# Layer-normed cross-attention with output projection, then a normed feed-forward, eight batches

A Trainium2 kernel in raw Bass, and a series of changes to it. Each change is traced through the code, then its result is given.

The kernel handles eight batches, each as a turn of 64 units; a prologue prepares batch 0, turns 0, 1, 6 and 7 are unrolled, and turns 2 to 5 run in a `Fori`. PE forms the projections, the scores twice (`nat` for row maxima, `st` for the exponentials), the weighted sums and the product of the two feed-forward matrices, with most operands split into a `hi` and a `lo` part and three products summed. ACT computes exponentials and `hi` parts, DVE row maxima and `lo` parts, Pool the inverse roots, `v` stacking and divisions, and SP the DMAs. Work for the previous and next batch is interleaved at fixed unit numbers, and the PSUM banks in `misc` are reused among these jobs. Order between engines comes from counting semaphores, whose thresholds are mostly linear in the batch number.

## The inputs

The reference program's inputs, by name, type and shape:

~~~text
x: float32 [8, 512, 256]
ctx_1024: float32 [8, 512, 256]
L0_xattn_Wq: float32 [256, 256]
L0_xattn_bq: float32 [256]
L0_xattn_Wk: float32 [256, 256]
L0_xattn_bk: float32 [256]
L0_xattn_Wv: float32 [256, 256]
L0_xattn_bv: float32 [256]
L0_xattn_Wo: float32 [256, 256]
L0_xattn_bo: float32 [256]
L0_ffn_W1: float32 [8, 1024, 256]
L0_ffn_b1: float32 [8, 1024]
L0_ffn_W2: float32 [8, 256, 1024]
L0_ffn_b2: float32 [8, 256]
~~~

## The kernel

This version passes the check below. Parts that the changes do not touch are left out, as marked.

~~~python
from contextlib import ExitStack
import concourse.bass as bass
from concourse import mybir
F32 = mybir.dt.float32
F32R = mybir.dt.float32r
ALU = mybir.AluOpType
ACT = mybir.ActivationFunctionType
AX = mybir.AxisListType
P = 128
B = 8
S = 512
D = 256
H = 16
HD = D // H
INTER = 1024
C = S // P
F = D // P
OC = INTER // P
QUADS = H // 4
UNITS = QUADS * 16
LEAD = 28
FIRST_LEAD = 22
EPS = 1e-5
SCALE = float(HD) ** -0.5
SLOTS = ((0, 0), (1, 0), (0, 1), (1, 1))
ZROW, MROW = 64, 96
KN, KS = MROW, MROW + 2
NATS = 3
LAST = B - 1
B2_STEPS = 11
WQ, WK, WV, WO = range(4)
ATTN_SPLIT = 56
QK_ORDER = ((1, 0), (1, 1), (0, 0), (0, 1))
QK_UNITS = (8, 9, 15, 16, 17, 19, 20, 21)
QK_BANKS = (0, 1, 0, 1)
FIRST_ORDER = ((1, 0), (0, 0), (1, 1), (0, 1))
FIRST_BANKS = (0, 4, 1, 5)
W21_UNITS = ((29, 31, 32, 33, 34, 35, 36, 37), (51, 53, 55, 57, 59, 60, 61, 63))
Z_UNITS = (43, 45, 47, 49)
HALF_UNITS = (10, 17, 20, 22)
LAST_WO_UNITS, LAST_WO_BANKS = (59, 60, 61, 63), (4, 5, 6, 1)
LAST_SUMS_BANK, LAST_INV_BANK = 2, 3
LAST_YT_BANKS = (4, 5)
LAST_Z_BANKS = (0, 3, 7, 2)
def xattn_ffn(nc, x, ctxT, wqT, bq, wkT, bk, wvT, bv, woT, bo, w1, b1, w2T, b2, out):
    with ExitStack() as stack:
        def sb(name, shape, dt=F32):
            return stack.enter_context(nc.sbuf_tensor(name, shape, dt))
        def pb(name):
            return stack.enter_context(nc.psum_tensor(name, [P, S], F32))
        def sem(name):
            return stack.enter_context(nc.semaphore(name))
# ... lines 53 to 105 left out
        inv_dram = nc.dram_tensor("inv_dram", (4, 2, S), F32, kind="Internal").ap()
# ... lines 107 to 191 left out
        def nat_of(n):
            return nat_bank[n % NATS if n < UNITS - 1 else 1]
# ... lines 194 to 200 left out
        CONSTS_QK = 4 * 16
        CONSTS = 4 * 16
        def wait(eng, s, value):
            if not (isinstance(value, int) and value <= 0):
                eng.wait_ge(s, value)
        def wait_apart(eng, s, value):
            wait(eng, s, value)
            if not isinstance(value, int):
                eng.sem_inc(passed[eng.engine], 1)
        def turns(eng, turn):
            turn(0, False, True, True)
            turn(1, True, True, True)
            with eng.Fori(2, B - 2) as b:
                turn(b, True, True, True)
            turn(B - 2, True, True, False)
            turn(B - 1, True, False, False)
        block = stack.enter_context(nc.Block())
        @block.sync
        def _(sp):
            def load_x(b):
                sp.dma_start(x_in[:, :, :], x[b].rearrange("(p c) d -> p c d", c=C)).then_inc(x_loaded, 16)
            def load_ctx(b):
                sp.dma_start(ctx_in[:, :, :], ctxT[b].rearrange("f p s -> p f s")).then_inc(ctx_loaded, 16)
            def load_y(b):
                wait_apart(sp, stored, 32 * b)
                sp.dma_start(y[:, :, :], x[b].rearrange("(p c) d -> p c d", c=C)).then_inc(y_loaded, 16)
            def load_ffn(b):
                sp.dma_start(w1_in[:, :, :], w1[b].rearrange("(p o) d -> p o d", o=OC)).then_inc(ffn_loaded, 16)
                sp.dma_start(w2_in[:, :, :], w2T[b].rearrange("(p o) d -> p o d", o=OC)).then_inc(ffn_loaded, 16)
                sp.dma_start(b1_in[:, :], b1[b].rearrange("(p o) -> p o", o=OC)).then_inc(ffn_loaded, 16)
                sp.dma_start(b2_in[:, :], b2[b].rearrange("(a d) -> a d", a=1)).then_inc(ffn_loaded, 16)
            def stack_quad(b, g, blocks_done=(3, 4)):
                wait_apart(sp, lo_ready, 4 * b + blocks_done[g // 2])
                wait_apart(sp, st_done, UNITS * (b - 1) + 16 * g + 16)
                rows = slice(64 * (g % 2), 64 * (g % 2) + 64)
                for s, halves in enumerate(SLOTS):
                    for which, dst in ((0, qs), (1, ks)):
                        src = (hi, lo)[halves[which]]
                        sp.dma_start(dst[16 * s:16 * s + 16, 4 * g:4 * g + 4, :].bitcast(F32),
                                     src[rows, which, g // 2, :].bitcast(F32)).then_inc(stacked[g], 16)
            def store_max(b, g):
                wait_apart(sp, max_ready, 4 * b + g + 1)
                wait_apart(sp, st_done, UNITS * (b - 1) + 16 * g + 16)
                for r, src in enumerate((max_hi, max_lo)):
                    dst = qs[MROW + r:MROW + r + 1, 4 * g:4 * g + 4, :].bitcast(F32)
                    sp.dma_start(dst.rearrange("a h (c t) -> a (h c) t", c=C),
                                 src[:, :].bitcast(F32)).then_inc(max_rows, 16)
            def store_out(b, half):
                wait_apart(sp, out_ready, 2 * b + half + 1)
                sp.dma_start(out[b].rearrange("(p c) d -> p c d", c=C)[:, 2 * half:2 * half + 2, :],
                             y[:, 2 * half:2 * half + 2, :]).then_inc(stored, 16)
            def gather_sums(b, pair):
                n = 2 * b + pair
                wait_apart(sp, even_out, n + 1)
                wait_apart(sp, odd_copied, n + 1)
                wait_apart(sp, recip_ready, n)
                sp.dma_start(sums[0:64, :], even_sum[16:P:32, :]).then_inc(sums_in, 16)
                sp.dma_start(sums[64:P, :], odd_sum[0:P:32, :]).then_inc(sums_in, 16)
            def save_inverse(b, pair):
                n = 2 * b + pair
                wait_apart(sp, recip_ready, n + 1)
                wait_apart(sp, inv_ready, 16 * n)
                for t in range(2):
                    sp.dma_start(inv_dram[:, t, :].rearrange("j (k i) -> j k i", i=32),
                                 inv_small[64 * t:64 * t + 64, :]).then_inc(inv_saved, 16)
            def spread_inverse(b, pair):
                n = 2 * b + pair
                wait_apart(sp, inv_saved, 32 * n + 32)
                wait_apart(sp, attn_ready, n)
                sp.dma_start(inv_sum[:, :],
                             inv_dram.rearrange("j t s -> (j t) s").unsqueeze(1).to_broadcast([8, HD, S]))\
                    .then_inc(inv_ready, 16)
            def turn(b, post, prep, load):
                if post:
                    gather_sums(b - 1, 1)
                    stack_quad(b, 3)
                store_max(b, 1)
                if post:
                    save_inverse(b - 1, 1)
                    spread_inverse(b - 1, 1)
                    wait_apart(sp, w21_done, 2 * b)
                    wait_apart(sp, b2_part_ready, b)
                    load_ffn(b)
                if prep:
                    stack_quad(b + 1, 0)
                store_max(b, 2)
                if load:
                    wait_apart(sp, norm_ready[0], 4 * (b + 2))
                    load_x(b + 2)
                    wait_apart(sp, v_done, 2 * (b + 2))
                    wait_apart(sp, qk_done, 4 * (b + 2))
                    load_ctx(b + 2)
                if prep:
                    stack_quad(b + 1, 1)
                gather_sums(b, 0)
                store_max(b, 3)
                if post:
                    store_out(b - 1, 0)
                    store_out(b - 1, 1)
                save_inverse(b, 0)
                spread_inverse(b, 0)
                load_y(b)
                if prep:
                    stack_quad(b + 1, 2)
                    store_max(b + 1, 0)
            def load_w(which, src, done):
                sp.dma_start(w_in[:, which], src.rearrange("(f p) d -> p f d", p=P)).then_inc(done, 16)
            load_x(0)
            load_ctx(0)
            load_w(WK, wkT, const_qk)
# ... lines 311 to 318 left out
            for g in range(QUADS):
                if g == 2:
                    sp.wait_ge(norm_ready[0], 4)
                    load_x(1)
                    sp.wait_ge(v_done, 2)
                    sp.wait_ge(qk_done, 4)
                    load_ctx(1)
                if g == 3:
                    store_max(0, 0)
                stack_quad(0, g, (2, 4))
            turns(sp, turn)
            store_out(LAST, 0)
            store_out(LAST, 1)
            sp.wait_ge(stored, 32 * B)
        @block.tensor
        def _(pe):
            mm = nc.tensor.matmul
            def nat(b, n):
                g, j, c = n // 16, n % 16 // 4, n % 4
                h = 4 * g + j
                if n % 16 == 0:
                    wait(pe, stacked[g], 128 * (b + 1))
                wait(pe, max_done, UNITS * b + {0: -3, 1: 0, 2: -1, UNITS - 1: n - 1}.get(n, n - 2))
                mm(nat_of(n)[:, :], qs[0:KN, h, c * P:(c + 1) * P], ks[0:KN, h, :],
                   start=True, stop=True).then_inc(nat_done, 1)
            def st(b, u):
                g, kc, j = u // 16, u % 16 // 4, u % 4
                h = 4 * g + j
                if u % 16 == 0:
                    wait(pe, max_rows, 32 * (4 * b + g + 1))
                wait(pe, exp_done, UNITS * b + u - 1)
                mm(st_bank[u % 2][:, :], ks[0:KS, h, kc * P:(kc + 1) * P], qs[0:KS, h, :],
                   start=True, stop=True).then_inc(st_done, 1)
            def pv(b, n):
                g, kc = n // 4, n % 4
                if kc == 0:
                    wait(pe, v_stacked, 4 * b + g + 1)
                    pair = 2 * b + g // 2
                    if g % 2:
                        wait(pe, even_out, pair + 1)
                    else:
                        wait(pe, odd_out, pair)
                wait(pe, exp_done, UNITS * b + 4 * n + 4)
                for j in range(4):
                    last = mm(pv_bank[32 * j:32 * j + 32, :], vs[:, kc, 4 * g + j, :],
                              probs[n % 2][:, j, :], start=(kc == 0), stop=(kc == 3),
                              tile_position=(0, 32 * j), skip_group_check=True)
                last.then_inc(pv_done, 1)
            def product(dst, left, right, start=True, stop=True):
                for n, (i, j) in enumerate(((0, 0), (1, 0), (0, 1))):
                    last = mm(dst, left[i], right[j], start=start and n == 0, stop=stop and n == 2)
                return last
            def halves(pair, *index):
                return [t[index] for t in pair]
            ALL = slice(None)
# ... lines 374 to 378 left out
            def xT(b, f, bank):
                wait(pe, norm_ready[0], 4 * b + 4)
                transposeT(bank, f, xT_done)
            def yT(b, f, bank):
                wait(pe, norm_ready[1], 4 * b + 4)
                transposeT(bank, f, yT_done)
            def maxT(b, g, bank):
                wait(pe, max_done, UNITS * b + 16 * g + 16)
                nc.tensor.transpose(misc[bank][0:16, 0:P], neg_max[:, g % 2, :],
                                    ident[:, :]).then_inc(maxT_done, 1)
            def qk(b, i, bank, f, order=QK_ORDER):
                which, m = order[i]
                src, w = ((normedT_hi, normedT_lo), WQ) if which == 0 else ((ctx_hi, ctx_lo), WK)
                last = product(misc[bank][:, :], halves((w_hi, w_lo), ALL, w, f, slice(m * P, (m + 1) * P)),
                               halves(src, ALL, f, ALL), start=(f == 0), stop=(f == F - 1))
                if f == F - 1:
                    last.then_inc(qk_done, 1)
            def v(b, c, bank):
                if c == 0:
                    wait(pe, ctx_ready, b + 1)
                for f in range(F):
                    last = product(misc[bank][:, (c % 2) * D:(c % 2 + 1) * D],
                                   halves((ctx_hi, ctx_lo), ALL, f, slice(c * P, (c + 1) * P)),
                                   halves((w_hi, w_lo), ALL, WV, f, ALL), start=(f == 0), stop=(f == F - 1))
                if c % 2:
                    last.then_inc(v_done, 1)
            def wo_part(dst, c, f):
                return product(dst, halves((attnT_hi, attnT_lo), ALL, f, slice(c * P, (c + 1) * P)),
                               halves((w_hi, w_lo), ALL, WO, f, ALL), start=(f == 0), stop=(f == F - 1))
            def wo_(b, c, bank):
                if c == 0:
                    wait(pe, attn_ready, 2 * b + 2)
                for f in range(F):
                    last = wo_part(misc[bank][:, (c % 2) * D:(c % 2 + 1) * D], c, f)
                if c % 2:
                    last.then_inc(wo_done, 1)
            def b2sum(b, bank):
                wait(pe, b2_part_ready, b + 1)
                mm(misc[bank][:, 0:D], ones[:, :], b2_part[:, 0, :], start=True, stop=True).then_inc(b2_done, 1)
            def z_part(dst, c, f, start):
                return product(dst, halves((normedT_hi, normedT_lo), ALL, f, slice(c * P, (c + 1) * P)),
                               halves((w21_hi, w21_lo), ALL, f, ALL), start=start, stop=(f == F - 1))
# ... lines 421 to 428 left out
            def w21_part(b, n, bank):
                f, o = n // OC, n % OC
                if n == 0:
                    wait(pe, ffn_loaded, 64 * (b + 1))
                last = mm(misc[bank][:, 0:D], w1_in[:, o, f * P:(f + 1) * P], w2_in[:, o, :],
                          start=(o == 0), stop=(o == OC - 1))
                if o == OC - 1:
                    last.then_inc(w21_done, 1)
            def jobs(b, u, post, prep):
# ... lines 438 to 471 left out
                if post:
                    if u == 24:
                        wait(pe, lo_ready, 4 * b + 8 if prep else 0)
                        wait(pe, max_ready, 4 * b + 2)
                    if u in (24, 25):
# ... lines 477 to 487 left out
                        wait(pe, y_ready, 2 * b - 1)
                    w21_part(b, n, 1)
                if post:
                    if u == 36:
                        wait(pe, b2_ready, b)
                        yT(b - 1, 0, 0)
                    if u == 40:
                        wait(pe, w21_first, b + 1)
                        yT(b - 1, 1, 1)
                if u == 39:
                    wait(pe, yT_ready, 2 * b - 1 if post else 0)
                    wait(pe, max_ready, 4 * b + 3)
                    maxT(b, 3, 0)
                if post and u in Z_UNITS:
                    c = Z_UNITS.index(u)
                    if c == 0:
                        wait(pe, max_ready, 4 * b + 4)
                    z(b - 1, c, c // 2)
                if u in W21_UNITS[1]:
                    n = W21_UNITS[1].index(u)
                    if n == 0:
                        wait(pe, out_ready, 2 * b - 1 if post else 0)
                        wait(pe, max_ready, 4 * b + 4)
                    w21_part(b, OC + n, 0)
                if not prep and u in LAST_WO_UNITS:
                    c = LAST_WO_UNITS.index(u)
                    if c == 0:
                        wait(pe, attn_ready, 2 * b + 1)
                        wait(pe, max_done, UNITS * B)
                        wait(pe, out_ready, 2 * b)
                    wo_part(misc[LAST_WO_BANKS[c]][:, 0:D], c, 0)
                if u == 54 and prep:
                    wait(pe, out_ready, 2 * b if post else 0)
                    wait(pe, w21_first, b + 1)
                    maxT(b + 1, 0, 1)
            def turn(b, post, prep, load):
                for u in range(UNITS):
                    st(b, u)
                    for row, n in nats_of(b, u, post, prep):
                        nat(row, n)
                    if u % 4 == 2:
                        if u > 4:
                            pv(b, u // 4 - 1)
                        elif post:
                            pv(b - 1, 15)
                    jobs(b, u, post, prep)
            pe.wait_ge(ctx_ready, 1)
            pe.wait_ge(w_ready, 1)
            for i in (0,):
                for f in range(F):
                    qk(0, i, FIRST_BANKS[i], f, FIRST_ORDER)
            pe.wait_ge(pool_set, 3)
            xT(0, 0, 2)
            xT(0, 1, 3)
            pe.wait_ge(xT_ready, 2)
            pe.wait_ge(w_ready, 2)
            for i in (1, 2, 3):
                for f in range(F):
                    qk(0, i, FIRST_BANKS[i], f, FIRST_ORDER)
            pe.wait_ge(w_ready, 4)
            for c in range(C):
                v(0, c, 6 + c // 2)
            pe.wait_ge(lo_ready, 4)
            for n in range(OC):
                w21_part(0, n, 1)
            pe.wait_ge(rows_set, 2)
            pe.wait_ge(dve_set, 6)
            pe.wait_ge(v_ready, 2)
            for n in range(FIRST_LEAD):
                nat(0, n)
                if n == 17:
                    maxT(0, 0, 0)
            pe.wait_ge(rows_set, 4)
            turns(pe, turn)
            pv(LAST, 15)
            pe.wait_ge(last_comb, 1)
            pe.wait_ge(exp_done, UNITS * B)
            for c in range(C):
                last = mm(misc[LAST_SUMS_BANK][:, 8 * c:8 * c + 8], odd_sum[:, c * P:(c + 1) * P],
                          pick[:, :, :].rearrange("p j t -> p (j t)"), start=True, stop=True)
            last.then_inc(last_sums, 1)
            pe.wait_ge(last_recip, 1)
            for c in range(C):
                last = mm(misc[LAST_INV_BANK][:, c * P:(c + 1) * P],
                          even_sum[:, c * P:(c + 1) * P], ident[:, :], start=True, stop=True)
            last.then_inc(last_inv, 1)
            pe.wait_ge(last_attn, 1)
            for c in range(C):
                wo_part(misc[LAST_WO_BANKS[c]][:, 0:D], c, 1).then_inc(last_wo, 1)
            pe.wait_ge(b2_part_ready, B)
            pe.wait_ge(w21_ready, B)
            pe.wait_ge(odd_out, 2 * B)
            for c in range(C):
                mm(misc[LAST_Z_BANKS[c]][:, 0:D], ones[:, :], b2_part[:, 0, :], start=True, stop=False)
            pe.wait_ge(norm_ready[1], 4 * LAST + 2)
            pe.wait_ge(last_norm, 2)
            for f in range(F):
                transposeT(LAST_YT_BANKS[f], f, yT_done)
            for c in range(C):
                for f in range(F):
                    if c == 0:
                        pe.wait_ge(yT_ready, 2 * LAST + f + 1)
                    last = z_part(misc[LAST_Z_BANKS[c]][:, 0:D], c, f, False)
                last.then_inc(last_z, 1)
        @block.scalar
        def _(act):
            def exp(b, u):
                kc, j = u // 4, u % 4
                wait(act, st_done, UNITS * b + u + 1)
                if j == 0:
                    wait(act, pv_done, 16 * b + kc - 1)
                act.activation(probs[kc % 2][:, j, :], st_bank[u % 2][:, :], ACT.Exp).then_inc(exp_done, 1)
            def xT_copy(b, f, bank):
                wait(act, xT_done, 2 * b + f + 1)
                wait(act, z_done, 2 * (b - 2))
                wait(act, qk_done, 4 * b)
                act.activation(normedT_hi[:, f, :], misc[bank][:, :], ACT.Copy).then_inc(xT_hi, 1)
            def yT_copy(b, f, bank, prep):
                wait(act, yT_done, 2 * b + f + 1)
                wait(act, qk_done, 4 * (b + 2) if prep else 0)
                wait(act, z_done, 2 * b)
                act.activation(normedT_hi[:, f, :], misc[bank][:, :], ACT.Copy).then_inc(yT_hi, 1)
            def hi_half(b, i, bank, order=QK_ORDER):
                which, m = order[i]
                wait(act, qk_done, 4 * b + i + 1)
                for g in (2 * m, 2 * m + 1):
                    wait(act, stacked[g], 128 * b)
                act.activation(hi[:, which, m, :], misc[bank][:, :], ACT.Identity,
                               bias=bqk[:, which, m:m + 1]).then_inc(hi_ready, 1)
            def even_quad(b, pair):
                n = 2 * b + pair
                wait(act, pv_done, 16 * b + 8 * pair + 4)
                wait(act, odd_out, n)
                wait(act, sums_in, 32 * n)
                act.activation(even_sum[:, :], pv_bank[:, :], ACT.Copy).then_inc(even_out, 1)
            def mask_even(b, pair):
                n = 2 * b + pair
                wait(act, even_out, n + 1)
                act.activation(even_ctx[:, :], even_sum[:, :], ACT.Copy,
                               scale=half_lo[:, 0:1]).then_inc(even_masked, 1)
            def odd_quad(b, pair):
                n = 2 * b + pair
                wait(act, pv_done, 16 * b + 8 * pair + 8)
                wait(act, sums_in, 32 * n)
                act.activation(odd_sum[:, :], pv_bank[:, :], ACT.Copy).then_inc(odd_copied, 1)
            def normalise(which, b, src, c0, c1):
                wait(act, rstd_ready[which], b + 1)
                for c in range(c0, c1):
                    act.activation(normed[:, c, :], src[:, c, :], ACT.Identity, bias=shift[which][:, c:c + 1],
                                   scale=rstd[which][:, c:c + 1]).then_inc(norm_ready[which], 1)
            def b2_copy(b):
                wait(act, b2_done, b + 1)
                wait(act, yb_ready, b)
                act.activation(b2_all[:, :], misc[0][:, 0:D], ACT.Copy).then_inc(b2_ready, 1)
            def w21_copy_first(b):
                wait(act, w21_done, 2 * b + 1)
                wait(act, w21_ready, b)
                act.activation(w21_half[:, :], misc[1][:, 0:D], ACT.Copy).then_inc(w21_first, 1)
# ... lines 646 to 651 left out
            def ctx_split(b):
                wait(act, ctx_loaded, 16 * (b + 1))
                wait(act, v_done, 2 * b)
                wait(act, qk_done, 4 * b)
                act.activation(ctx_hi[:, :, :], ctx_in[:, :, :], ACT.Copy).then_inc(ctx_hi_ready, 1)
            def attn_split(b, pair):
                n = 2 * b + pair
                wait(act, divided, n + 1)
                wait(act, wo_done, 2 * b)
                act.activation(attnT_hi[:, pair, :], pair_ctx[:, :], ACT.Copy).then_inc(attn_hi_ready, 1)
            def turn(b, post, prep, load):
                for u in range(UNITS):
# ... lines 664 to 685 left out
                    if not prep and u == 57:
                        wait(act, sums_in, 32 * (2 * b + 1))
                        act.activation(odd_sum[:, :], even_sum[:, :], ACT.Copy,
                                       scale=half_hi[:, 0:1]).then_inc(last_even, 1)
                    if post:
                        if u == 32:
# ... lines 692 to 702 left out
                        w21_copy_first(b)
                    if post and u == 41:
                        yT_copy(b - 1, 1, 1, prep)
                    if post and u == 21:
                        attn_split(b - 1, 1)
                    if load and u == 43:
                        ctx_split(b + 2)
                    if u == ATTN_SPLIT:
                        attn_split(b, 0)
            act.wait_ge(const_qk, CONSTS_QK)
            act.activation(w_hi[:, WK], w_in[:, WK], ACT.Copy).then_inc(w_hi_ready, 1)
            ctx_split(0)
            act.activation(w_hi[:, WQ], w_in[:, WQ], ACT.Copy, scale=SCALE).then_inc(w_hi_ready, 1)
            act.activation(bqk[:, 0, :], bq_in[:, :], ACT.Copy, scale=SCALE).then_inc(act_set, 1)
            normalise(0, 0, x_in, 0, C)
            act.wait_ge(act_set, 1)
            hi_half(0, 0, FIRST_BANKS[0], FIRST_ORDER)
            xT_copy(0, 0, 2)
            xT_copy(0, 1, 3)
            act.wait_ge(const_in, CONSTS)
            for w in (WV, WO):
                act.activation(w_hi[:, w], w_in[:, w], ACT.Copy).then_inc(w_hi_ready, 1)
            for i in (1, 2, 3):
                hi_half(0, i, FIRST_BANKS[i], FIRST_ORDER)
            w21_copy_first(0)
            act.wait_ge(dve_set, 4)
            act.wait_ge(w_ready, 4)
            act.wait_ge(ctx_loaded, 32)
            ctx_split(1)
            turns(act, turn)
            w21_copy(LAST)
            attn_split(LAST, 1)
            act.wait_ge(yT_done, 2 * LAST)
            normalise(1, LAST, y, 0, 2)
            for f in range(F):
                yT_copy(LAST, f, LAST_YT_BANKS[f], False)
        @block.vector
        def _(dve):
            def row_max(b, n):
                g = n // 16
                wait(dve, nat_done, UNITS * b + n + 1)
                if n % 16 == 0:
                    wait(dve, maxT_done, 4 * b + g - 1)
                dve.tensor_reduce(neg_max[:, g % 2, n % 16:n % 16 + 1], nat_of(n)[:, :], AX.X, ALU.max,
                                  negate=True).then_inc(max_done, 1)
            def max_halves(b, g, bank):
                wait(dve, maxT_done, 4 * b + g + 1)
                wait(dve, max_rows, 32 * (4 * b + g))
                dve.tensor_copy(max_hi[:, :], misc[bank][0:16, 0:P]).then_inc(maxhi_ready, 1)
                wait(dve, maxhi_ready, 4 * b + g + 1)
                dve.tensor_tensor(max_lo[:, :], misc[bank][0:16, 0:P], max_hi[:, :].bitcast(F32),
                                  ALU.subtract).then_inc(max_ready, 1)
            def statistics(which, b, src, c0, c1):
                wait(dve, aggr_done[which], 4 * b)
                for c in range(c0, c1):
                    dve.bn_stats(stats[which][:, c, :], src[:, c, :]).then_inc(stat_done[which], 1)
            def aggregate(which, b):
                wait(dve, stat_done[which], 4 * b + 4)
                wait_apart(dve, norm_ready[which], 4 * b)
                for c in range(C):
                    dve.bn_aggr(mean_var[which][:, c, :], stats[which][:, c, :]).then_inc(aggr_done[which], 1)
            def lo_half(b, i, bank, order=QK_ORDER):
                which, m = order[i]
                wait(dve, hi_ready, 4 * b + i + 1)
                dve.scalar_tensor_tensor(lo[:, which, m, :], misc[bank][:, :], bqk[:, which, m:m + 1],
                                         hi[:, which, m, :].bitcast(F32), ALU.add,
                                         ALU.subtract).then_inc(lo_ready, 1)
            def rest(dst, src, hi_part, done):
                dve.tensor_tensor(dst, src, hi_part.bitcast(F32), ALU.subtract).then_inc(done, 1)
            def xT_rest(b, f, bank):
                wait(dve, xT_hi, 2 * b + f + 1)
                wait(dve, qk_done, 4 * b)
                wait(dve, z_done, 2 * (b - 2))
                rest(normedT_lo[:, f, :], misc[bank][:, :], normedT_hi[:, f, :], xT_ready)
# ... lines 777 to 786 left out
            def w_rest(w):
                wait(dve, w_hi_ready, (WK, WQ, WV, WO).index(w) + 1)
                dve.scalar_tensor_tensor(w_lo[:, w], w_in[:, w], SCALE if w == WQ else 1.0,
                                         w_hi[:, w].bitcast(F32), ALU.mult, ALU.subtract).then_inc(w_ready, 1)
            def v_copy(b, half, bank):
                wait(dve, v_done, 2 * b + half + 1)
                wait(dve, v_stacked, 4 * b)
                dve.tensor_tensor(v_nat[:, 2 * half:2 * half + 2, :],
                                  misc[bank][:, :].rearrange("p (c d) -> p c d", c=2), bv_all[:, :, :].to_broadcast([P, 2, D]),
                                  ALU.add).then_inc(v_ready, 1)
            def odd_quad(b, pair):
                n = 2 * b + pair
                wait(dve, odd_copied, n + 1)
                wait(dve, even_masked, n + 1)
                wait(dve, attn_ready, n)
                dve.scalar_tensor_tensor(pair_ctx[:, :], pv_bank[:, :], half_hi[:, 0:1], even_ctx[:, :],
                                         ALU.mult, ALU.add).then_inc(odd_out, 1)
            def invert(b, pair):
                n = 2 * b + pair
                wait_apart(dve, sums_in, 32 * n + 32)
                wait_apart(dve, inv_saved, 32 * n)
                dve.reciprocal(inv_small[:, :], sums[:, :]).then_inc(recip_ready, 1)
# ... lines 809 to 816 left out
            def out_half(b, half, bank):
                wait(dve, z_done, 2 * b + half + 1)
                wait(dve, yb_ready, b + 1)
                dve.tensor_tensor(y[:, 2 * half:2 * half + 2, :],
                                  misc[bank][:, :].rearrange("p (c d) -> p c d", c=2),
                                  y[:, 2 * half:2 * half + 2, :], ALU.add).then_inc(out_ready, 1)
            def turn(b, post, prep, load):
                for u in range(UNITS):
# ... lines 825 to 857 left out
                        max_halves(b, 2, 0)
                    if post:
                        if u in (26, 29):
                            half = (u - 26) // 3
                            y_half(b - 1, half, 1 - half)
                        if u == 30:
                            aggregate(1, b - 1)
                    if u == 35:
                        odd_quad(b, 0)
                    if u == 40:
                        max_halves(b, 3, 0)
                    if post and u in (46, 50):
                        half = (u - 46) // 4
                        out_half(b - 1, half, half)
                    if u == 44:
                        invert(b, 0)
                    if u == 55 and prep:
                        max_halves(b + 1, 0, 1)
            dve.memset(ones[:, :], 1.0).then_inc(dve_set, 1)
            dve.memset(ks[ZROW:MROW, 0:8, :].bitcast(F32), 0.0).then_inc(dve_set, 1)
            dve.wait_ge(pool_set, 3)
            halves = ident[:, :].rearrange("p (j h d) -> p h j d", j=4, h=2)
            dve.tensor_reduce(half_lo[:, :], halves[:, 0], AX.XY, ALU.add).then_inc(dve_set, 1)
            dve.tensor_reduce(half_hi[:, :], halves[:, 1], AX.XY, ALU.add).then_inc(dve_set, 1)
            dve.wait_ge(x_loaded, 16)
            statistics(0, 0, x_in, 0, 4)
            aggregate(0, 0)
            dve.tensor_copy(pick[:, :, 0], halves[:, 1, :, 0])
            dve.tensor_copy(pick[:, :, 1], halves[:, 0, :, 0]).then_inc(dve_set, 1)
            dve.memset(ks[ZROW:MROW, 8:H, :].bitcast(F32), 0.0).then_inc(dve_set, 1)
            w_rest(WK)
            dve.wait_ge(ctx_hi_ready, 1)
            rest(ctx_lo[:, :, :], ctx_in[:, :, :], ctx_hi[:, :, :], ctx_ready)
            w_rest(WQ)
            dve.wait_ge(act_set, 1)
            lo_half(0, 0, FIRST_BANKS[0], FIRST_ORDER)
            for f in range(F):
                xT_rest(0, f, 2 + f)
            w_rest(WV)
            w_rest(WO)
            for i in (1, 2, 3):
                lo_half(0, i, FIRST_BANKS[i], FIRST_ORDER)
            v_copy(0, 0, 6)
            v_copy(0, 1, 7)
            for n in range(FIRST_LEAD):
                row_max(0, n)
                if n == 18:
                    max_halves(0, 0, 0)
            turns(dve, turn)
            dve.wait_ge(pv_done, 16 * B)
            dve.wait_ge(last_even, 1)
            dve.scalar_tensor_tensor(odd_sum[:, :], pv_bank[:, :], half_lo[:, 0:1], odd_sum[:, :],
                                     ALU.mult, ALU.add).then_inc(last_comb, 1)
            dve.wait_ge(even_masked, 2 * B)
            dve.wait_ge(attn_ready, 2 * LAST + 1)
            dve.scalar_tensor_tensor(pair_ctx[:, :], pv_bank[:, :], half_hi[:, 0:1], even_ctx[:, :],
                                     ALU.mult, ALU.add).then_inc(odd_out, 1)
            w21_rest(LAST)
            dve.wait_ge(last_sums, 1)
            dve.wait_ge(inv_saved, 32 * (2 * LAST + 1))
            dve.reciprocal(inv_small[:, :], misc[LAST_SUMS_BANK][:, 0:32]).then_inc(recip_ready, 1)
            dve.wait_ge(recip_ready, 2 * B)
            dve.tensor_copy(even_sum[:, :].rearrange("p (k i) -> p k i", i=HD),
                            inv_small[:, :].unsqueeze(2).to_broadcast([P, 32, HD])).then_inc(last_recip, 1)
            dve.wait_ge(last_inv, 1)
            dve.wait_ge(odd_out, 2 * B)
            dve.wait_ge(wo_done, 2 * LAST)
            dve.tensor_tensor(pair_ctx[:, :], pair_ctx[:, :], misc[LAST_INV_BANK][:, :],
                              ALU.mult).then_inc(divided, 1)
# ... lines 927 to 950 left out
        def _(pool):
            def inverse_root(which, b):
                wait(pool, aggr_done[which], 4 * b + 4)
                wait_apart(pool, norm_ready[which], 4 * b)
                pool.tensor_scalar(var_eps[which][:, :], mean_var[which][:, :, 1], EPS, None,
                                   ALU.add).then_inc(root_step[which], 1)
                wait(pool, root_step[which], 3 * b + 1)
                pool.tensor_tensor(rstd[which][:, :], var_eps[which][:, :], neg_half[:, :],
                                   ALU.pow).then_inc(root_step[which], 1)
                wait(pool, root_step[which], 3 * b + 2)
                pool.tensor_tensor(shift[which][:, :], mean_var[which][:, :, 0], rstd[which][:, :],
                                   ALU.mult).then_inc(root_step[which], 1)
                wait_apart(pool, root_step[which], 3 * b + 3)
                pool.tensor_scalar(shift[which][:, :], shift[which][:, :], -1.0, None,
                                   ALU.mult).then_inc(rstd_ready[which], 1)
            def v_stack(b, g):
                wait(pool, v_ready, 2 * b + 2)
                wait_apart(pool, pv_done, 16 * (b - 1) + 4 * g + 4)
                at = 16 * (g % 2)
                pool.tensor_copy(vs[:, :, 4 * g:4 * g + 4, at:at + 16],
                                 v_nat[:, :, 64 * g:64 * g + 64].rearrange("p c (h d) -> p c h d", h=4))\
                    .then_inc(v_stacked, 1)
            def divide(b, pair):
                n = 2 * b + pair
                wait(pool, inv_ready, 16 * n + 16)
                wait(pool, odd_out, n + 1)
                pool.tensor_tensor(pair_ctx[:, :], pair_ctx[:, :], inv_sum[:, :], ALU.mult).then_inc(divided, 1)
            def attn_rest(b, pair):
                n = 2 * b + pair
                wait(pool, attn_hi_ready, n + 1)
                pool.tensor_tensor(attnT_lo[:, pair, :], pair_ctx[:, :], attnT_hi[:, pair, :].bitcast(F32),
                                   ALU.subtract).then_inc(attn_ready, 1)
            def ctx_rest(b):
                wait(pool, ctx_hi_ready, b + 1)
                pool.tensor_tensor(ctx_lo[:, :, :], ctx_in[:, :, :], ctx_hi[:, :, :].bitcast(F32),
                                   ALU.subtract).then_inc(ctx_ready, 1)
            def add_bo(b):
                wait(pool, y_loaded, 16 * (b + 1))
                for c in range(C):
                    last = pool.tensor_tensor(y[:, c, :], y[:, c, :], bo_all[:, :], ALU.add)
                last.then_inc(xbo_ready, 1)
            def add_b2(b):
# ... lines 993 to 996 left out
                last.then_inc(yb_ready, 1)
            def b2_parts(b):
                wait(pool, ffn_loaded, 64 * (b + 1))
                wait(pool, b2_done, b)
                pool.tensor_tensor(b2_part[:, 0:4, :], w2_in[:, 0:4, :],
                                   b1_in[:, 0:4].unsqueeze(2).to_broadcast([P, 4, D]),
                                   ALU.mult).then_inc(b2_step, 1)
                for k in range(4):
                    wait(pool, b2_step, B2_STEPS * b + 2 * k + 1)
                    pool.tensor_tensor(b2_part[:, 4, :], w2_in[:, 4 + k, :],
                                       b1_in[:, 4 + k:5 + k].to_broadcast([P, D]), ALU.mult).then_inc(b2_step, 1)
                    wait(pool, b2_step, B2_STEPS * b + 2 * k + 2)
                    pool.tensor_tensor(b2_part[:, k, :], b2_part[:, k, :], b2_part[:, 4, :],
                                       ALU.add).then_inc(b2_step, 1)
                for k, width in enumerate((2, 1)):
                    wait(pool, b2_step, B2_STEPS * b + k + 9)
                    pool.tensor_tensor(b2_part[:, 0:width, :], b2_part[:, 0:width, :],
                                       b2_part[:, width:2 * width, :], ALU.add).then_inc(b2_step, 1)
                wait(pool, b2_step, B2_STEPS * b + B2_STEPS)
                pool.tensor_tensor(b2_part[0:1, 0, :], b2_part[0:1, 0, :], b2_in[:, :],
                                   ALU.add).then_inc(b2_part_ready, 1)
            def turn(b, post, prep, load):
                if prep:
                    inverse_root(0, b + 1)
                if post:
                    v_stack(b, 3)
                    divide(b - 1, 1)
                if prep:
                    v_stack(b + 1, 0)
                if post:
                    attn_rest(b - 1, 1)
                    inverse_root(1, b - 1)
                    add_b2(b - 1)
                if prep:
                    v_stack(b + 1, 1)
                if load:
                    ctx_rest(b + 2)
                divide(b, 0)
                b2_parts(b)
                attn_rest(b, 0)
                if prep:
                    v_stack(b + 1, 2)
                add_bo(b)
            pool.memset(ident[:, :], 0.0).then_inc(pool_set, 1)
            pool.memset(neg_half[:, :], -0.5).then_inc(pool_set, 1)
            pool.wait_ge(pool_set, 1)
            pool.affine_select(out=ident[:, :], in_=ident[:, :], compare_op=ALU.not_equal, fill=1.0, base=0,
                               pattern=[[-1, P]], channel_multiplier=1).then_inc(pool_set, 1)
            pool.wait_ge(pool_set, 3)
            pool.memset(qs[ZROW:MROW, 0:8, :].bitcast(F32), 0.0).then_inc(rows_set, 1)
            pool.wait_ge(rows_set, 1)
            inverse_root(0, 0)
            pool.wait_ge(rstd_ready[0], 1)
            pool.memset(qs[ZROW:MROW, 8:H, :].bitcast(F32), 0.0).then_inc(rows_set, 1)
            pool.wait_ge(rows_set, 2)
            pool.memset(vs[:, :, :, :], 1.0).then_inc(rows_set, 1)
            pool.wait_ge(rows_set, 3)
            pool.memset(ks[MROW:KS, :, :].bitcast(F32), 1.0).then_inc(rows_set, 1)
            pool.wait_ge(rows_set, 4)
            pool.wait_ge(const_in, CONSTS)
# ... lines 1057 to 1061 left out
def kernel(**inputs):
# ... lines 1063 to 1066 left out
    def by_quad(w):
        return w.reshape((2, 2, 4, HD) + w.shape[1:]).swapaxes(2, 3).reshape(w.shape)
# ... lines 1069 to 1087 left out
    args = [nc.dram_tensor(k, v.shape, mybir.dt.from_np(v.dtype), kind="ExternalInput").ap()
            for k, v in arrays.items()]
    args.append(nc.dram_tensor("out", (B, S, D), F32, kind="ExternalOutput").ap())
# ... lines 1091 to 1094 left out
~~~

## The check

Each version is built for the chip and then run in the instruction-level simulator with its race detector on. The run must end, and the outputs must be finite and agree with the reference within bounds. A version can fail by a data race (a PSUM bank conflict among them), a semaphore race, a deadlock, NaN or inf, wrong values, a read of memory that it has not written, or a refusal by the build. The simulator fills memory that was never written with NaN and refuses most reads of bytes that still belong to an earlier tile.

## Change 1, to the kernel above

~~~diff
--- before.py
+++ after.py
@@ -1031,11 +1031,13 @@
                     v_stack(b + 1, 1)
                 if load:
                     ctx_rest(b + 2)
+                b2_parts(b)
                 divide(b, 0)
-                b2_parts(b)
                 attn_rest(b, 0)
                 if prep:
                     v_stack(b + 1, 2)
+                if load:
+                    inverse_root(0, b + 2)
                 add_bo(b)
             pool.memset(ident[:, :], 0.0).then_inc(pool_set, 1)
             pool.memset(neg_half[:, :], -0.5).then_inc(pool_set, 1)
~~~

In the Pool engine's `turn`, this change runs `b2_parts(b)` ahead of `divide(b, 0)` and adds `inverse_root(0, b + 2)` under `load`, beside the existing `inverse_root(0, b + 1)` under `prep`. Two things are to be checked: whether `root_step[0]` and `rstd_ready[0]` advance by exactly one `inverse_root` per batch, as their waits count, and whether the `ffn_loaded` and `b2_done` waits in `b2_parts(b)` can be met before `divide(b, 0)` runs.

`inverse_root(0, b)` raises `root_step[0]` three times and `rstd_ready[0]` once, and its `pow` waits for `3 * b + 1`. The prologue leaves 3. Turn 0 has both `prep` and `load`, so it runs batches 1 and 2 and leaves 9. Turn 1 has `prep` and runs batch 2 again: `tensor_scalar` writes `var_eps[0]` on the way to count 10, while the `pow` that reads it waits for 7, passed in turn 0. The Trainium skill's GPSIMD page says that completion does not hold back the next Pool instruction, so the read is unordered against that write.

The repeat also lifts `rstd_ready[0]` to 4 on batch 2's numbers, the value `normalise` wants for batch 3. That increment comes two instructions after the `pow`, so the unordered read is met first.

At the second place, SP issues `load_ffn(b)` before `spread_inverse(b, 0)`, which feeds `divide(b, 0)`, and `b2sum` for `b - 1` waits on `b2_part_ready` at `b`. Neither asks for `divided`, so the swap closes no circle.

Verdict: it fails with a data race.

Result: the version failed with a data race.

~~~text
RaceCondition: Single-core race (core 0)
READ(var_eps0) without proper synchronization with prior op WRITE(var_eps0) which is Pool instruction #52, but this READ is only synchronized with Pool instructions through #46.
Prior Instruction I-6411 :  PL TensorScalarPtr wait:S[xnorm_ready]>=8 out=[dt.float32@var_eps0_set:[[4, 128], [1, 4]]] in=[dt.float32@mean_var0_set+1:[[8, 128], [2, 4]], 0.00001] op0=AluOpType.add reverse0=False op1=AluOpType.bypass reverse1=False apply_transpose=False is_tensor_scalar_addr=False is_scalar_tensor_tensor=False is_tensor_tensor_scan=False negate_second_output=False  update:S[xroot_step]++1
[cut]
~~~

## Change 2, to the kernel above

~~~diff
--- before.py
+++ after.py
@@ -29,16 +29,16 @@
 LAST = B - 1
 B2_STEPS = 11
 WQ, WK, WV, WO = range(4)
-ATTN_SPLIT = 56
+ATTN_SPLIT = 59
 QK_ORDER = ((1, 0), (1, 1), (0, 0), (0, 1))
 QK_UNITS = (8, 9, 15, 16, 17, 19, 20, 21)
 QK_BANKS = (0, 1, 0, 1)
 FIRST_ORDER = ((1, 0), (0, 0), (1, 1), (0, 1))
 FIRST_BANKS = (0, 4, 1, 5)
 W21_UNITS = ((29, 31, 32, 33, 34, 35, 36, 37), (51, 53, 55, 57, 59, 60, 61, 63))
-Z_UNITS = (43, 45, 47, 49)
+Z_UNITS = (44, 45, 47, 48)
 HALF_UNITS = (10, 17, 20, 22)
-LAST_WO_UNITS, LAST_WO_BANKS = (59, 60, 61, 63), (4, 5, 6, 1)
+LAST_WO_BANKS = (4, 5, 6, 1)
 LAST_SUMS_BANK, LAST_INV_BANK = 2, 3
 LAST_YT_BANKS = (4, 5)
 LAST_Z_BANKS = (0, 3, 7, 2)
@@ -294,11 +294,12 @@
                     stack_quad(b + 1, 1)
                 gather_sums(b, 0)
                 store_max(b, 3)
+                save_inverse(b, 0)
                 if post:
                     store_out(b - 1, 0)
+                spread_inverse(b, 0)
+                if post:
                     store_out(b - 1, 1)
-                save_inverse(b, 0)
-                spread_inverse(b, 0)
                 load_y(b)
                 if prep:
                     stack_quad(b + 1, 2)
@@ -494,7 +495,7 @@
                     if u == 40:
                         wait(pe, w21_first, b + 1)
                         yT(b - 1, 1, 1)
-                if u == 39:
+                if u == 41:
                     wait(pe, yT_ready, 2 * b - 1 if post else 0)
                     wait(pe, max_ready, 4 * b + 3)
                     maxT(b, 3, 0)
@@ -509,13 +510,6 @@
                         wait(pe, out_ready, 2 * b - 1 if post else 0)
                         wait(pe, max_ready, 4 * b + 4)
                     w21_part(b, OC + n, 0)
-                if not prep and u in LAST_WO_UNITS:
-                    c = LAST_WO_UNITS.index(u)
-                    if c == 0:
-                        wait(pe, attn_ready, 2 * b + 1)
-                        wait(pe, max_done, UNITS * B)
-                        wait(pe, out_ready, 2 * b)
-                    wo_part(misc[LAST_WO_BANKS[c]][:, 0:D], c, 0)
                 if u == 54 and prep:
                     wait(pe, out_ready, 2 * b if post else 0)
                     wait(pe, w21_first, b + 1)
@@ -560,6 +554,11 @@
             pe.wait_ge(rows_set, 4)
             turns(pe, turn)
             pv(LAST, 15)
+            pe.wait_ge(attn_ready, 2 * LAST + 1)
+            pe.wait_ge(max_done, UNITS * B)
+            pe.wait_ge(out_ready, 2 * LAST)
+            for c in range(C):
+                wo_part(misc[LAST_WO_BANKS[c]][:, 0:D], c, 0)
             pe.wait_ge(last_comb, 1)
             pe.wait_ge(exp_done, UNITS * B)
             for c in range(C):
@@ -864,10 +863,10 @@
                             aggregate(1, b - 1)
                     if u == 35:
                         odd_quad(b, 0)
-                    if u == 40:
+                    if u == 42:
                         max_halves(b, 3, 0)
-                    if post and u in (46, 50):
-                        half = (u - 46) // 4
+                    if post and u in (46, 49):
+                        half = (u - 46) // 3
                         out_half(b - 1, half, half)
                     if u == 44:
                         invert(b, 0)
@@ -1016,7 +1015,7 @@
                 pool.tensor_tensor(b2_part[0:1, 0, :], b2_part[0:1, 0, :], b2_in[:, :],
                                    ALU.add).then_inc(b2_part_ready, 1)
             def turn(b, post, prep, load):
-                if prep:
+                if not post:
                     inverse_root(0, b + 1)
                 if post:
                     v_stack(b, 3)
@@ -1031,11 +1030,13 @@
                     v_stack(b + 1, 1)
                 if load:
                     ctx_rest(b + 2)
+                b2_parts(b)
                 divide(b, 0)
-                b2_parts(b)
                 attn_rest(b, 0)
                 if prep:
                     v_stack(b + 1, 2)
+                if load:
+                    inverse_root(0, b + 2)
                 add_bo(b)
             pool.memset(ident[:, :], 0.0).then_inc(pool_set, 1)
             pool.memset(neg_half[:, :], -0.5).then_inc(pool_set, 1)
~~~

This change retimes the `maxT`, `z`, `out_half` and `attn_split` units, moves the last batch's first `wo_part` products past the turns, and reorders the SP stores and Pool's `inverse_root` and `b2_parts`. Two things are to be checked: whether `inverse_root(0, ...)` runs once per batch with its `aggr_done[0]` and `norm_ready[0]` waits reachable, and whether each reused `misc` bank is drained before its next writer.

The `if not post` call runs in turn 0 alone, for batch 1. The `load` call runs in turns 0 to 5, for batches 2 to 7. With the prologue's batch 0 that is eight calls, one per batch. `load` in turn `b` matches `prep` in turn `b + 1`, so on Pool the call only crosses `add_bo(b)`. Its `norm_ready[0]` value, 4(b+2), is the one SP needs before `load_x(b + 2)`, which precedes `load_y(b)`. `statistics`, `aggregate` and `normalise` never wait for `xbo_ready`. The kernel passes with this call ahead of `attn_rest(b, 1)`, which `wo_` for batch `b` needs, so that work is not queued behind anything that needs those products either. Both waits are reachable.

In `misc[0]`, `maxT(b, 3, 0)` at unit 41 waits for `max_ready` 4b+3, DVE reads at 42, and `z` at 44 waits for 4b+4. `out_half` reads at 46 and 49, after `z` at 45 and 48. `w21_part` at 51 and `maxT(b + 1, 0, 1)` at 54 wait for `out_ready` 2b-1 and 2b. Each of these waits is met from a lower unit. `attn_split` at 59 delays `attn_ready` 2b+1, which `spread_inverse(b, 1)` wants in the next turn and the moved `wo_part` after the turns.

After the turns, `wo_part` waits for `attn_ready` 15, `max_done` 512 and `out_ready` 14. Its groups in banks 4, 5, 6 and 1 stay undisturbed while sums and inverses use 2 and 3.

Verdict: it passes the check.

Result: the version passed the check.

## Change 3, on top of change 2

This one passes the check and is taken as given; later changes start from it.

~~~diff
--- before.py
+++ after.py
@@ -19,7 +19,7 @@
 QUADS = H // 4
 UNITS = QUADS * 16
 LEAD = 28
-FIRST_LEAD = 22
+FIRST_LEAD = 26
 EPS = 1e-5
 SCALE = float(HD) ** -0.5
 SLOTS = ((0, 0), (1, 0), (0, 1), (1, 1))
@@ -326,7 +326,7 @@
                     load_ctx(1)
                 if g == 3:
                     store_max(0, 0)
-                stack_quad(0, g, (2, 4))
+                stack_quad(0, g)
             turns(sp, turn)
             store_out(LAST, 0)
             store_out(LAST, 1)
@@ -387,8 +387,8 @@
                 wait(pe, max_done, UNITS * b + 16 * g + 16)
                 nc.tensor.transpose(misc[bank][0:16, 0:P], neg_max[:, g % 2, :],
                                     ident[:, :]).then_inc(maxT_done, 1)
-            def qk(b, i, bank, f, order=QK_ORDER):
-                which, m = order[i]
+            def qk(b, i, bank, f):
+                which, m = QK_ORDER[i]
                 src, w = ((normedT_hi, normedT_lo), WQ) if which == 0 else ((ctx_hi, ctx_lo), WK)
                 last = product(misc[bank][:, :], halves((w_hi, w_lo), ALL, w, f, slice(m * P, (m + 1) * P)),
                                halves(src, ALL, f, ALL), start=(f == 0), stop=(f == F - 1))
@@ -527,25 +527,27 @@
                     jobs(b, u, post, prep)
             pe.wait_ge(ctx_ready, 1)
             pe.wait_ge(w_ready, 1)
-            for i in (0,):
-                for f in range(F):
-                    qk(0, i, FIRST_BANKS[i], f, FIRST_ORDER)
+            for f in range(F):
+                qk(0, 0, FIRST_BANKS[0], f)
             pe.wait_ge(pool_set, 3)
             xT(0, 0, 2)
             xT(0, 1, 3)
+            for f in range(F):
+                qk(0, 1, FIRST_BANKS[1], f)
             pe.wait_ge(xT_ready, 2)
             pe.wait_ge(w_ready, 2)
-            for i in (1, 2, 3):
+            for i in (2, 3):
                 for f in range(F):
-                    qk(0, i, FIRST_BANKS[i], f, FIRST_ORDER)
-            pe.wait_ge(w_ready, 4)
+                    qk(0, i, FIRST_BANKS[i], f)
+            pe.wait_ge(w_ready, 3)
             for c in range(C):
                 v(0, c, 6 + c // 2)
             pe.wait_ge(lo_ready, 4)
             for n in range(OC):
                 w21_part(0, n, 1)
             pe.wait_ge(rows_set, 2)
-            pe.wait_ge(dve_set, 6)
+            pe.wait_ge(dve_set, 5)
+            pe.wait_ge(act_set, 1)
             pe.wait_ge(v_ready, 2)
             for n in range(FIRST_LEAD):
                 nat(0, n)
@@ -606,8 +608,8 @@
                 wait(act, qk_done, 4 * (b + 2) if prep else 0)
                 wait(act, z_done, 2 * b)
                 act.activation(normedT_hi[:, f, :], misc[bank][:, :], ACT.Copy).then_inc(yT_hi, 1)
-            def hi_half(b, i, bank, order=QK_ORDER):
-                which, m = order[i]
+            def hi_half(b, i, bank):
+                which, m = QK_ORDER[i]
                 wait(act, qk_done, 4 * b + i + 1)
                 for g in (2 * m, 2 * m + 1):
                     wait(act, stacked[g], 128 * b)
@@ -708,21 +710,25 @@
                         ctx_split(b + 2)
                     if u == ATTN_SPLIT:
                         attn_split(b, 0)
+            act.wait_ge(dve_set, 1)
+            act.activation(ks[ZROW:MROW, 8:H, :], ones[ZROW:MROW, 0:1].unsqueeze(2).to_broadcast([MROW - ZROW, 8, S]),
+                           ACT.Copy, scale=0.0).then_inc(act_set, 1)
             act.wait_ge(const_qk, CONSTS_QK)
             act.activation(w_hi[:, WK], w_in[:, WK], ACT.Copy).then_inc(w_hi_ready, 1)
             ctx_split(0)
             act.activation(w_hi[:, WQ], w_in[:, WQ], ACT.Copy, scale=SCALE).then_inc(w_hi_ready, 1)
             act.activation(bqk[:, 0, :], bq_in[:, :], ACT.Copy, scale=SCALE).then_inc(act_set, 1)
             normalise(0, 0, x_in, 0, C)
-            act.wait_ge(act_set, 1)
-            hi_half(0, 0, FIRST_BANKS[0], FIRST_ORDER)
+            act.wait_ge(act_set, 2)
+            hi_half(0, 0, FIRST_BANKS[0])
             xT_copy(0, 0, 2)
             xT_copy(0, 1, 3)
+            hi_half(0, 1, FIRST_BANKS[1])
             act.wait_ge(const_in, CONSTS)
-            for w in (WV, WO):
-                act.activation(w_hi[:, w], w_in[:, w], ACT.Copy).then_inc(w_hi_ready, 1)
-            for i in (1, 2, 3):
-                hi_half(0, i, FIRST_BANKS[i], FIRST_ORDER)
+            act.activation(w_hi[:, WV], w_in[:, WV], ACT.Copy).then_inc(w_hi_ready, 1)
+            hi_half(0, 2, FIRST_BANKS[2])
+            act.activation(w_hi[:, WO], w_in[:, WO], ACT.Copy).then_inc(w_hi_ready, 1)
+            hi_half(0, 3, FIRST_BANKS[3])
             w21_copy_first(0)
             act.wait_ge(dve_set, 4)
             act.wait_ge(w_ready, 4)
@@ -760,8 +766,8 @@
                 wait_apart(dve, norm_ready[which], 4 * b)
                 for c in range(C):
                     dve.bn_aggr(mean_var[which][:, c, :], stats[which][:, c, :]).then_inc(aggr_done[which], 1)
-            def lo_half(b, i, bank, order=QK_ORDER):
-                which, m = order[i]
+            def lo_half(b, i, bank):
+                which, m = QK_ORDER[i]
                 wait(dve, hi_ready, 4 * b + i + 1)
                 dve.scalar_tensor_tensor(lo[:, which, m, :], misc[bank][:, :], bqk[:, which, m:m + 1],
                                          hi[:, which, m, :].bitcast(F32), ALU.add,
@@ -883,19 +889,19 @@
             aggregate(0, 0)
             dve.tensor_copy(pick[:, :, 0], halves[:, 1, :, 0])
             dve.tensor_copy(pick[:, :, 1], halves[:, 0, :, 0]).then_inc(dve_set, 1)
-            dve.memset(ks[ZROW:MROW, 8:H, :].bitcast(F32), 0.0).then_inc(dve_set, 1)
             w_rest(WK)
             dve.wait_ge(ctx_hi_ready, 1)
             rest(ctx_lo[:, :, :], ctx_in[:, :, :], ctx_hi[:, :, :], ctx_ready)
             w_rest(WQ)
-            dve.wait_ge(act_set, 1)
-            lo_half(0, 0, FIRST_BANKS[0], FIRST_ORDER)
+            dve.wait_ge(act_set, 2)
+            lo_half(0, 0, FIRST_BANKS[0])
             for f in range(F):
                 xT_rest(0, f, 2 + f)
+            lo_half(0, 1, FIRST_BANKS[1])
             w_rest(WV)
+            lo_half(0, 2, FIRST_BANKS[2])
             w_rest(WO)
-            for i in (1, 2, 3):
-                lo_half(0, i, FIRST_BANKS[i], FIRST_ORDER)
+            lo_half(0, 3, FIRST_BANKS[3])
             v_copy(0, 0, 6)
             v_copy(0, 1, 7)
             for n in range(FIRST_LEAD):
~~~

## Change 4, on top of change 3

~~~diff
--- before.py
+++ after.py
@@ -19,7 +19,7 @@
 QUADS = H // 4
 UNITS = QUADS * 16
 LEAD = 28
-FIRST_LEAD = 26
+FIRST_LEAD = 22
 EPS = 1e-5
 SCALE = float(HD) ** -0.5
 SLOTS = ((0, 0), (1, 0), (0, 1), (1, 1))
@@ -33,8 +33,7 @@
 QK_ORDER = ((1, 0), (1, 1), (0, 0), (0, 1))
 QK_UNITS = (8, 9, 15, 16, 17, 19, 20, 21)
 QK_BANKS = (0, 1, 0, 1)
-FIRST_ORDER = ((1, 0), (0, 0), (1, 1), (0, 1))
-FIRST_BANKS = (0, 4, 1, 5)
+FIRST_BANKS = (0, 1, 4, 5)
 W21_UNITS = ((29, 31, 32, 33, 34, 35, 36, 37), (51, 53, 55, 57, 59, 60, 61, 63))
 Z_UNITS = (44, 45, 47, 48)
 HALF_UNITS = (10, 17, 20, 22)
@@ -229,8 +228,8 @@
                 sp.dma_start(w2_in[:, :, :], w2T[b].rearrange("(p o) d -> p o d", o=OC)).then_inc(ffn_loaded, 16)
                 sp.dma_start(b1_in[:, :], b1[b].rearrange("(p o) -> p o", o=OC)).then_inc(ffn_loaded, 16)
                 sp.dma_start(b2_in[:, :], b2[b].rearrange("(a d) -> a d", a=1)).then_inc(ffn_loaded, 16)
-            def stack_quad(b, g, blocks_done=(3, 4)):
-                wait_apart(sp, lo_ready, 4 * b + blocks_done[g // 2])
+            def stack_quad(b, g):
+                wait_apart(sp, lo_ready, 4 * b + 3 + g // 2)
                 wait_apart(sp, st_done, UNITS * (b - 1) + 16 * g + 16)
                 rows = slice(64 * (g % 2), 64 * (g % 2) + 64)
                 for s, halves in enumerate(SLOTS):
~~~

This change returns `FIRST_LEAD` to 22, drops `FIRST_ORDER`, sets `FIRST_BANKS` to `(0, 1, 4, 5)`, and has `stack_quad` compute its `lo_ready` threshold as `4 * b + 3 + g // 2`. Two things are to be checked: whether `misc[1]` and `misc[4]` are free of other accesses while their new `qk` blocks occupy them, and whether that threshold covers every `hi` and `lo` block `stack_quad` copies.

`QK_ORDER` lists the blocks (1, 0), (1, 1), (0, 0), (0, 1), and `FIRST_BANKS` now reads 0, 1, 4, 5, so blocks 1 and 2 trade banks. Until `lo_ready` reaches 4, PE's other targets are banks 2 and 3 for `xT` and 6 and 7 for `v`. Inside a bank, `hi_half` waits for `qk_done` i+1 and `lo_half` for `hi_ready` i+1, so PE, ACT and DVE visit it in turn, which the Trainium skill's PSUM page requires. PE waits for `lo_ready` 4 before `w21_part(0, n, 1)` refills `misc[1]` and before any `nat`. Both banks are free while their blocks occupy them.

For batch 0, `4 * b + 3 + g // 2` gives 3 for quads 0 and 1 and 4 for quads 2 and 3, the numbers the tuple `(3, 4)` held. Quads 0 and 1 copy `m` = 0, blocks 0 and 2; the third `lo_half` raises `lo_ready` to 3, and each `lo_half` follows its `hi_half`. Quads 2 and 3 copy blocks 1 and 3, covered by 4. `FIRST_LEAD` bounds the `nat` and `row_max` prologues alike, at the printed kernel's 22.

Verdict: it passes the check.

Result: the version passed the check.
